# A change to a kernel

A Trainium2 kernel in raw Bass. Each change is traced through the code before it is run; then its result is given, and at the end why.

## The inputs

From the reference program:

~~~python
kernel_name = 'mk_prb_d1_jaxref_r4_09bffb'
_drawn_inputs = setup_inputs
def setup_inputs(seed: int=0):
    np.random.seed(seed)
    _w = jnp.asarray
    def _L0_attn_setup():
        import jax, jax.numpy as jnp
        import numpy as np
        import math
        N_EMBD = 512
        N_HEADS = 16
        HEAD_DIM = N_EMBD // N_HEADS
        CTX = 512
        def alibi_bias(seq_len: int, n_heads: int) -> jnp.ndarray:
            i = jnp.arange(seq_len)[:, None]
            j = jnp.arange(seq_len)[None, :]
            pos = jnp.where(j <= i, (j - i).astype(jnp.float32), 0.0)
            slopes = 2.0 ** (-8.0 / jnp.arange(1, n_heads + 1, dtype=jnp.float32))
            return slopes[:, None, None] * pos[None, :, :]
        def causal_mask(seq_len: int) -> jnp.ndarray:
            i = jnp.arange(seq_len)[:, None]
            j = jnp.arange(seq_len)[None, :]
            return jnp.where(j > i, -jnp.inf, 0.0).astype(jnp.float32)
        key = jax.random.key(seed)
        k_x, k_qkv, k_o = jax.random.split(key, 3)
        scale = 1.0 / math.sqrt(N_EMBD)
        x = jax.random.normal(k_x, (2, CTX, N_EMBD), dtype=jnp.float32)
        W_qkv = jax.random.normal(k_qkv, (N_EMBD, 3 * N_EMBD), dtype=jnp.float32) * scale
        W_o = jax.random.normal(k_o, (N_EMBD, N_EMBD), dtype=jnp.float32) * scale
        return {'x': x, 'W_qkv': W_qkv, 'W_o': W_o}
    _L0_attn_in = _L0_attn_setup()
    def _L0_ffn_setup():
        import jax, jax.numpy as jnp
        import numpy as np
        B, S, H, E = (4, 512, 512, 8)
        key = jax.random.key(seed)
        k_x, k_wg, k_w, k_b = jax.random.split(key, 4)
        x = jax.random.normal(k_x, (B, S, H), dtype=jnp.float32)
        wg = jax.random.normal(k_wg, (H, E), dtype=jnp.float32) * (1.0 / np.sqrt(H))
        W = jax.random.normal(k_w, (E, H, H), dtype=jnp.float32) * (1.0 / np.sqrt(H))
        b = jax.random.normal(k_b, (E, H), dtype=jnp.float32) * 0.01
        return {'x': x, 'wg': wg, 'W': W, 'b': b}
    _L0_ffn_in = _L0_ffn_setup()
    _d = {'L0_attn_x': _L0_attn_in['x'], 'L0_attn_W_qkv': _L0_attn_in['W_qkv'], 'L0_attn_W_o': _L0_attn_in['W_o'], 'L0_ffn_wg': _L0_ffn_in['wg'], 'L0_ffn_W': _L0_ffn_in['W'], 'L0_ffn_b': _L0_ffn_in['b']}
    _x0 = _d['L0_attn_x']
    _d['L0_attn_x'] = jax.random.normal(jax.random.fold_in(jax.random.key(seed), 1), (2, 2048, 512), dtype=_x0.dtype)
    del _x0
    return _d
def setup_inputs(seed=0):
    import zlib
    import numpy as np
    out = dict(_drawn_inputs(seed))
    spreads = {}
    factors = {'L0_ffn_b': 8.0}
    for name, (base, spread) in spreads.items():
        noise = np.random.default_rng([zlib.crc32(name.encode()), seed]).standard_normal(out[name].shape)
        drawn = base * np.exp(spread * noise) if base else spread * noise
        out[name] = jnp.asarray(drawn.astype(out[name].dtype))
    for name, factor in factors.items():
        out[name] = (out[name] * factor).astype(out[name].dtype)
    return out
~~~

## The kernel

This version passes the check below. Parts that the changes do not touch are left out, as marked.

~~~python
from contextlib import ExitStack
import numpy as np
import concourse.bass as bass
from concourse import mybir
from concourse.alu_op_type import AluOpType as ALU
F32 = mybir.dt.float32
F32R = mybir.dt.float32r
BF16 = mybir.dt.bfloat16
I32 = mybir.dt.int32
ACT = mybir.ActivationFunctionType
AX = mybir.AxisListType
P = 128
B, S, D = 2, 2048, 512
H, DH = 16, 32
E = 8
N = B * S
CH = 512
NCH = N // CH
TPC = CH // P
NT = N // P
KC = D // P
HG = P // DH
G = B * H // HG
GB = H // HG
QT = S // P
QC = S // CH
# ... lines 27 to 31 left out
SCALE = float(np.float32(1.0) / np.sqrt(np.float32(DH)))
SLOPES = [float(np.float32(2.0) ** (np.float32(-8.0) / np.float32(i))) for i in range(1, H + 1)]
ROW_ALIBI = 3 * DH
ROW_MAX = ROW_ALIBI + 2 * QC
ROWS = ROW_MAX + 2
AUG_ROWS = ROWS - ROW_ALIBI
SUB = DH
STEPS = CH // SUB
DIAG_ROWS = ROWS + STEPS
# ... lines 41 to 43 left out
MAX_UNITS = [(i, kc, hh) for i in range(QT) for kc in range(i // TPC + 1) for hh in range(HG)]
# ... lines 45 to 48 left out
for _r, (_c, _jb) in enumerate(ROUNDS):
# ... lines 50 to 54 left out
for _c, _sizes in LOT_SIZES.items():
    _off = [r for r, (c, jb) in enumerate(ROUNDS) if c == _c and jb < TPC * _c]
# ... lines 57 to 60 left out
QUAD_OF = {r: t for t, rounds in enumerate(QUAD_ROUNDS) for r in rounds}
# ... lines 62 to 67 left out
DIAG_OF = {r: n for n, r in enumerate(r for r in range(NR) if r not in QUAD_OF)}
NDIAG = len(DIAG_OF)
FIRST_SUM = [min(r for r, (cc, _) in enumerate(ROUNDS) if cc == c and (r not in QUAD_OF or r - 2 in QUAD_LAST))
             for c in range(QC)]
LAST_ROUND = [max(r for r, (cc, _) in enumerate(ROUNDS) if cc == c) for c in range(QC)]
UNIT, FOLD, TURN, SPLIT = "unit", "fold", "turn", "split"
OF_CHUNK = [[u for u, (i, _, _) in enumerate(MAX_UNITS) if i // TPC == c] for c in range(QC)]
def spread(events, rounds):
    n = len(rounds)
    return {r: events[len(events) * k // n:len(events) * (k + 1) // n] for k, r in enumerate(rounds)}
def units_of(dg, *chunks):
    return [(dg, UNIT, u) for c in chunks for u in OF_CHUNK[c]]
def plan(parts, chains):
    out = [[] for _ in range(NR)]
    for part in parts:
        for r, events in part.items():
            out[r] += events
    for dg, c, r in chains:
        out[r] = [(dg, FOLD, c), *out[r], (dg, TURN, c)]
        out[r + 1] = [(dg, SPLIT, c), *out[r + 1]]
# ... lines 88 to 92 left out
LATE = [(0, UNIT, u) for _, _, u in STREAM[RATE * (NR - AHEAD):]]
# ... lines 94 to 97 left out
PLAN_FIRST = plan([spread(units_of(0, 2), range(0, 9)), spread(units_of(0, 3), range(9, 21)),
                   spread(units_of(1, 0, 1, 2), range(21, NR - 2)), spread(EARLY[OF_CHUNK[3][0]:], range(NR - 2, NR))],
                  [(0, 1, 0), (0, 2, 9), (0, 3, 21), (1, 0, 24), (1, 1, 30), (1, 2, NR - 2)])
def max_banks(this, before, ahead):
    mine = [e for events in this for e in events if e[1] in (UNIT, TURN)]
    theirs = [e for events in before for e in events if e[1] in (UNIT, TURN)]
    out = {}
    for k, e in enumerate(mine):
# ... lines 106 to 109 left out
        elif theirs:
            dg, kind, n = theirs[len(theirs) - 1 - bank]
            last = (dg - ahead, kind, n)
# ... lines 113 to 118 left out
def visit(plan, r0):
    scores = [(j, (r, hh, None)) for j, (r, hh) in enumerate((r, hh) for r in (r0, r0 + 1) for hh in range(HG))]
    events = [e for r in (r0, r0 + 1) for e in plan[r] if e[1] in (UNIT, TURN)]
    maxima = [(k * len(scores) / len(events) + (-0.5 if k < M_BANKS else 0.5), (None, None, e)) for k, e in enumerate(events)]
    return [what for _, what in sorted(scores + maxima, key=lambda place: place[0])]
def plan_of(g, last):
    if last:
        return PLAN_LAST, BANKS_LAST
    if isinstance(g, int) and g == 0:
# ... lines 128 to 137 left out
class Memory:
    pass
def wait_past(eng, sem, count):
    if not isinstance(count, int) or count > 0:
# ... lines 142 to 146 left out
def prenorm_alibi_attention_plus_top1_experts(nc, x, w_qkv, w_o, w_g, w_e, b_e, out):
# ... lines 148 to 150 left out
    m.q_hi_d = nc.dram_tensor("q_hi_d", [G, P, S], F32).ap()
    m.q_lo_d = nc.dram_tensor("q_lo_d", [G, P, S], F32).ap()
    m.k_hi_d = nc.dram_tensor("k_hi_d", [G, P, S], F32).ap()
    m.k_lo_d = nc.dram_tensor("k_lo_d", [G, P, S], F32).ap()
    m.v_d = nc.dram_tensor("v_d", [N, D], F32).ap()
    m.xn_d = nc.dram_tensor("xn_d", [N, D], F32).ap()
    m.y_d = nc.dram_tensor("y_d", [G, P, S], F32).ap()
    m.slot_token_d = nc.dram_tensor("slot_token_d", [SLOT_TILES * P, 1], I32).ap()
    m.slot_y_d = nc.dram_tensor("slot_y_d", [SLOT_TILES * P, D], F32).ap()
    m.k_rows_d = nc.dram_tensor("k_rows_d", [AUG_ROWS, H, S], F32).ap()
    m.q_rows_d = nc.dram_tensor("q_rows_d", [AUG_ROWS, HG, S], F32).ap()
    m.steps_d = nc.dram_tensor("steps_d", [2, STEPS, CH], F32).ap()
    with ExitStack() as held:
        def sb(name, shape, dt):
            return held.enter_context(nc.sbuf_tensor(name, shape, dt))
        m.ident = sb("ident", [P, P], F32)
        m.mask_row = sb("mask_row", [P, CH], BF16)
        m.ones = sb("ones", [P, DH], F32)
# ... lines 169 to 180 stand in the diff
            m.wo_lo = right("wo_lo", [P, KC, D], F32R)
            m.yT = right("yT", [P, Y_BUFS, KC, CH], F32)
            run_experts(nc, m)
        combine(nc, m)
def project_and_route(nc, m):
    NQK = 2 * D // P
    NG = NQK + TPC
    BANKS = 4
    TURN_AT = {5: (0, 1), 6: (2, 3)}
    THIRDS = 3
    SPLIT_AT = {2: 1, 5: 2}
    NV = 12
    EIGHTS = P // H
    KEYS = S // EIGHTS
    with ExitStack() as c:
# ... lines 196 to 211 stand in the diff
        stats = sb("stats", [P, TPC, 6], F32)
        mean2 = sb("mean2", [P, TPC], F32)
        diff = sb("diff", [P, TPC], F32)
        spread = sb("spread", [P, TPC], F32)
        mean = sb("mean", [P, TPC], F32)
        diff_sq = sb("diff_sq", [P, TPC], F32)
        between = sb("between", [P, TPC], F32)
        var_eps = sb("var_eps", [P, TPC], F32)
        root = sb("root", [P, TPC], F32)
        inv = sb("inv", [P, TPC], F32)
        inv_sq = sb("inv_sq", [P, TPC], F32)
        near_one = sb("near_one", [P, TPC], F32)
        factor = sb("factor", [P, TPC], F32)
# ... lines 225 to 267 left out
        group_ps = pb("group_ps", [P, BANKS, CH], F32)
        trans_ps = pb("trans_ps", [P, 2, CH], F32)
        router_ps = pb("router_ps", [P, CH], F32)
        log_ps = pb("log_ps", [P, NT, 2 * E], F32)
        rank_ps, total_ps = (trans_ps[:, b, 0:NT * E].rearrange("p (n e) -> p n e", e=E) for b in (0, 1))
        x_loaded = [sem("x_loaded0"), sem("x_loaded1")]
        x_first = [sem(f"x_first{a}") for a in range(TPC - 1)]
        stats_done, var_done, root_done, xn_done = sem("stats_done"), sem("var_done"), sem("root_done"), sem("xn_done")
        xn_stored = [sem("xn_stored0"), sem("xn_stored1")]
        transposed, tr_hi_done, tr_lo_done = sem("transposed"), sem("tr_hi_done"), sem("tr_lo_done")
        router_done, router_copied = sem("router_done"), sem("router_copied")
        group_done, copied, lo_done = sem("group_done"), sem("copied"), sem("lo_done")
        hi_stored = [sem(f"hi_stored{i}") for i in range(BANKS)]
        lo_stored = [sem(f"lo_stored{i}") for i in range(BANKS)]
        v_stored = [sem("v_stored0"), sem("v_stored1")]
        w_loaded, wg_loaded = [sem(f"w_loaded{t}") for t in range(THIRDS)], sem("wg_loaded")
# ... lines 284 to 289 stand in the diff
            sem("made"), sem("logits_ready"), sem("shifted"), sem("exp_done"), sem("step_done"), sem("hot_ready"),
            sem("counted"))
        def is_first(ch):
            return isinstance(ch, int) and ch == 0
        def chunk_pairs(eng, body):
            body(0, 0, True)
            body(0, 1, True)
            with eng.Fori(1, NCH // 2 - 1) as i:
                body(i, 0, True)
                body(i, 1, True)
            body(NCH // 2 - 1, 0, True)
            body(NCH // 2 - 1, 1, False)
        with nc.Block() as block:
            @block.sync
            def _(sp):
                x_c = m.x.rearrange("(c a p) d -> c p a d", a=TPC, p=P)
                xn_c = m.xn_d.rearrange("(c a p) d -> c p a d", a=TPC, p=P)
                v_c = m.v_d.rearrange("(n p) d -> n p d", p=P)
                for a in range(TPC):
                    sp.dma_start(xt[:, 0, a], x_c[0][:, a]).then_inc(x_loaded[0] if a == TPC - 1 else x_first[a], 16)
                sp.dma_start(wg_f[:], m.w_g.rearrange("(k p) n -> p k n", p=P)).then_inc(wg_loaded, 16)
                w_k = m.w_qkv.rearrange("(k p) n -> p k n", p=P)
                for t in range(THIRDS):
# ... lines 313 to 318 stand in the diff
                    sp.wait_ge(xn_done, (ch + 1) * TPC)
                    sp.dma_start(xn_c[ch], xn[:, half]).then_inc(xn_stored[half], 16)
                    if not isinstance(i, int) or i < NCH // 2 - 1:
                        sp.dma_start(xt[:, half], x_c[ch + 2]).then_inc(x_loaded[half], 16)
                    for e in range(NQK):
                        hi_d, lo_d = (m.q_hi_d, m.q_lo_d) if e < NQK // 2 else (m.k_hi_d, m.k_lo_d)
                        g = batch * GB + e % GB
                        sp.wait_ge(copied, ch * NG + e + 1)
# ... lines 327 to 332 stand in the diff
                chunk_pairs(sp, body)
                for s in (*hi_stored, *lo_stored):
                    sp.wait_ge(s, 16 * NCH * NQK // BANKS)
                for s in v_stored:
# ... lines 337 to 342 stand in the diff
                    nc.gpsimd.memset(t[:], 0.0).then_inc(blank, 1)
                pool.wait_ge(blank, 2)
                nc.gpsimd.affine_select(out=m.ident[:], in_=m.ident[:], compare_op=ALU.not_equal, fill=1.0, base=0,
                                        pattern=[[-1, P]], channel_multiplier=1).then_inc(ident_done, 1)
                nc.gpsimd.affine_select(out=m.mask_row[:, CH - P:CH], in_=m.mask_row[:, CH - P:CH], compare_op=ALU.is_ge, fill=NEG, base=0,
                                        pattern=[[-1, P]], channel_multiplier=1)
                nc.gpsimd.memset(m.ones[:], 1.0)
                for h in range(H):
                    here = slice(h * EIGHTS, (h + 1) * EIGHTS)
                    nc.gpsimd.memset(cols_row[0:1, 0, here], SLOPES[h]).then_inc(cols_set, 1)
                    nc.gpsimd.memset(cols_row[0:1, 1, here], float(h * S)).then_inc(cols_set, 1)
                pool.wait_ge(cols_set, 2 * H)
                pool.dma_start(slope_col[:, 0:1], cols_row[0:1, 0, :]).then_inc(cols_loaded, 16)
                pool.dma_start(passed_col[:, 0:1], cols_row[0:1, 1, :]).then_inc(cols_loaded, 16)
# ... lines 357 to 383 left out
                pool.wait_ge(group_done, 1)
                pool.wait_ge(filled, 2)
                q_row, k_row = (t.rearrange("r h (s n) -> r (h s) n", n=KEYS) for t in (m.q_rows_d, m.k_rows_d))
                pool.wait_ge(step_made, 5)
                pool.dma_start(m.steps_d.rearrange("t r n -> r t n"), steps[:]).then_inc(rows_stored, 16)
                for r in (2 * QC, 2 * QC + 1):
                    pool.dma_start(k_row[r], one_f[:, 0:KEYS]).then_inc(rows_stored, 16)
                    pool.dma_start(q_row[r], zero_f[0:HG * EIGHTS, 0:KEYS]).then_inc(rows_stored, 16)
                for r in range(2 * QC):
                    for c in range(QC):
                        fill = one_f if c == r // 2 else zero_f
                        pool.dma_start(m.q_rows_d[r, :, c * CH:(c + 1) * CH], fill[0:HG, 0:CH]).then_inc(rows_stored, 16)
                for c in range(QC):
                    t = 3 + 4 * c
                    if c:
                        pool.wait_ge(alibi_stored, 32 * c)
# ... lines 400 to 407 left out
                    pool.dma_start(k_row[2 * c], sk_hi[:].bitcast(F32)).then_inc(alibi_stored, 16)
                    pool.dma_start(k_row[2 * c + 1], sk_lo[:].bitcast(F32)).then_inc(alibi_stored, 16)
# ... lines 410 to 412 left out
                pool.wait_ge(rows_stored, 16 * (5 + 2 * QC * QC))
                pool.wait_ge(alibi_stored, 32 * QC)
            @block.vector
            def _(dve):
                def norm(ch, i, half):
                    for a in range(TPC):
                        if isinstance(ch, int) and ch == 0 and a < TPC - 1:
                            dve.wait_ge(x_first[a], 16)
                        elif a == TPC - 1 or not (isinstance(ch, int) and ch == 0):
                            dve.wait_ge(x_loaded[half], 16 * (i + 1))
                        nc.vector.bn_stats(stats[:, a], xt[:, half, a]).then_inc(stats_done, 1)
# ... lines 424 to 434 left out
                    nc.vector.scalar_tensor_tensor(var_eps[:], spread[:], 1.0 / D, between[:], ALU.mult,
# ... lines 436 to 447 left out
                    wait_past(dve, xn_stored[half], 16 * i)
                    wait_past(dve, transposed, (ch - 1) * KC)
                    for a in range(TPC):
                        nc.vector.tensor_scalar(xn[:, half, a], xt[:, half, a], mean[:, a:a + 1], rstd[:, a:a + 1],
                                                ALU.subtract, ALU.mult).then_inc(xn_done, 1)
                def low_weights(t):
                    dve.wait_ge(w_hi_done, t + 1)
                    here = slice(t * D, (t + 1) * D)
                    nc.vector.tensor_tensor(w_lo[:, :, here], w_f[:, :, here], w_hi[:, :, here].bitcast(F32), ALU.subtract).then_inc(
                        w_lo_done, 1)
                def low_parts(ch, half, tiles=range(KC)):
                    for k in tiles:
                        dve.wait_ge(tr_hi_done, ch * KC + k + 1)
                        nc.vector.tensor_tensor(xT_lo[:, half, k], trans_ps[:, k % 2], xT_hi[:, half, k].bitcast(F32),
# ... lines 462 to 534 left out
                def body(i, half, more):
# ... lines 536 to 538 left out
                    for e in range(NQK):
# ... lines 540 to 545 left out
                        dve.wait_ge(copied, ch * NG + e + 1)
                        wait_past(dve, lo_stored[e % BANKS], 16 * (ch * (NQK // BANKS) + e // BANKS))
                        nc.vector.scalar_tensor_tensor(st_lo[:, e % BANKS], group_ps[:, e % BANKS],
                                                       SCALE if e < NQK // 2 else 1.0, st_hi[:, e % BANKS].bitcast(F32),
# ... lines 550 to 563 left out
            def _(act):
# ... lines 565 to 567 left out
                def high_weights(t):
                    act.wait_ge(w_loaded[t], 16)
                    here = slice(t * D, (t + 1) * D)
                    nc.scalar.activation(w_hi[:, :, here], w_f[:, :, here], ACT.Copy).then_inc(w_hi_done, 1)
                def high_parts(ch, half, tiles=range(KC)):
                    for k in tiles:
                        act.wait_ge(transposed, ch * KC + k + 1)
                        nc.scalar.activation(xT_hi[:, half, k], trans_ps[:, k % 2], ACT.Copy).then_inc(tr_hi_done, 1)
                def body(i, half, more):
# ... lines 577 to 582 left out
                    for e in range(NQK):
# ... lines 584 to 590 left out
                        act.wait_ge(group_done, ch * NG + e + 1)
                        wait_past(act, hi_stored[e % BANKS], 16 * (ch * (NQK // BANKS) + e // BANKS))
                        nc.scalar.activation(st_hi[:, e % BANKS], group_ps[:, e % BANKS], ACT.Copy,
                                             scale=SCALE if e < NQK // 2 else 1.0).then_inc(copied, 1)
                    for a in range(TPC):
                        act.wait_ge(group_done, ch * NG + NQK + a + 1)
                        wait_past(act, v_stored[a % 2], 16 * (ch * (TPC // 2) + a // 2))
                        nc.scalar.activation(st_v[:, a % 2], group_ps[:, (NQK + a) % BANKS], ACT.Copy).then_inc(copied, 1)
# ... lines 599 to 603 left out
            def _(pe):
                def transposes(ch, half, tiles=range(KC)):
                    pe.wait_ge(xn_done, (ch + 1) * TPC)
                    for k in tiles:
                        wait_past(pe, tr_lo_done, ch * KC + k - 1)
                        for a in range(TPC):
                            last = nc.tensor.transpose(trans_ps[:, k % 2, a * P:(a + 1) * P],
                                                       xn[:, half, a, k * P:(k + 1) * P], m.ident[:])
                        last.then_inc(transposed, 1)
                def body(i, half, more):
# ... lines 614 to 616 left out
                    for k in range(KC):
                        for part in (xT_hi, xT_lo):
                            last = nc.tensor.matmul(router_ps[:], wg_parts[:, k], part[:, half, k],
                                                    start=(k == 0 and part is xT_hi), stop=(k == KC - 1 and part is xT_lo))
                    last.then_inc(router_done, 1)
                    for n in range(NG):
                        if n in TURN_AT and more:
                            transposes(ch + 1, 1 - half, TURN_AT[n])
                        if is_first(ch) and n in (NQK // 2, NQK):
                            pe.wait_ge(w_lo_done, 2 if n < NQK else THIRDS)
                        if n == 1 and not more:
                            pe.wait_ge(router_copied, NCH)
# ... lines 629 to 631 left out
                        if n == NQK and not more:
# ... lines 633 to 635 left out
                        if n == 0:
                            wait_past(pe, copied, ch * NG)
                        elif n >= BANKS:
                            pe.wait_ge(lo_done, ch * NQK + n - BANKS + 1)
                        for k in range(KC):
                            for p, (x_part, w_part) in enumerate(((xT_hi, w_hi), (xT_lo, w_hi), (xT_hi, w_lo))):
                                if n < NQK:
                                    lhs, rhs = w_part[:, k, n * P:(n + 1) * P], x_part[:, half, k]
                                else:
                                    a = n - NQK
                                    lhs, rhs = x_part[:, half, k, a * P:(a + 1) * P], w_part[:, k, 2 * D:3 * D]
                                last = nc.tensor.matmul(group_ps[:, n % BANKS], lhs, rhs,
                                                        start=(k == 0 and p == 0), stop=(k == KC - 1 and p == 2))
                        last.then_inc(group_done, 1)
# ... lines 650 to 652 left out
                pe.wait_ge(w_lo_done, 1)
                chunk_pairs(pe, body)
def attend(nc, m):
    with ExitStack() as c:
        sb = lambda n, s, d: c.enter_context(nc.sbuf_tensor(n, s, d))
        pb = lambda n, s, d: c.enter_context(nc.psum_tensor(n, s, d))
        sem = lambda n: c.enter_context(nc.semaphore(n))
        q_aug, k_aug = m.q_aug, m.k_aug
        v_sb = sb("v_sb", [P, 2, QT, P], F32)
        probs = sb("probs_sb", [P, P_SLOTS, HG, CH], F32)
        quad_sum = sb("quad_sum", [P, 2, HG, CH], F32)
        part_max = sb("part_max", [P, QT * HG, QC], F32)
        neg_max = sb("neg_max", [P, P], F32)
        max_hi = sb("max_hi", [HG * TPC, 2, P], F32R)
        max_lo = sb("max_lo", [HG * TPC, 2, P], F32R)
        acc_sb = sb("acc_sb", [P, 2, 2, CH], F32)
        y_sb, den_sb = acc_sb[:, :, 0], acc_sb[:, :, 1]
        den_fold = sb("den_fold", [P, CH // DH], F32)
        score_ps = pb("score_ps", [P, S_BANKS, CH], F32)
        max_ps = pb("max_ps", [P, M_BANKS, CH], F32)
# ... lines 673 to 679 stand in the diff
        max_scored, max_taken = sem("max_scored"), sem("max_taken")
        max_blank, neg_done, max_turned, max_hi_done, max_lo_done = (
            sem("max_blank"), sem("neg_done"), sem("max_turned"), sem("max_hi_done"), sem("max_lo_done"))
        scored, exp_done, pv_done, added, quad_used = (
            sem("scored"), sem("probs_ready"), sem("pv_done"), sem("quad_added"), sem("quad_used"))
        experts_loaded = sem("experts_loaded")
        accs_left, inverted, y_done = sem("accs_left"), sem("inverted"), sem("y_done")
        token = sb("token", [P, NT], I32)
        cleared = sem("cleared")
        token_made, tokens_stored = sem("token_made"), sem("tokens_stored")
# ... lines 690 to 695 stand in the diff
            step(0, 0, True, False)
            for g in range(1, G - 1):
                step(g, g % 2, False, False)
            step(G - 1, 1, False, True)
        def base(eng, g, per_group):
            if isinstance(g, int):
                return g * per_group
            r = eng.alloc_register(f"base{nc.next_id()}")
            eng.reg_mov(r, g * per_group)
            return eng.snap(r, min_val=2 * per_group, max_val=G * per_group)
# ... lines 706 to 718 stand in the diff
                    if g == 1:
                        load_steps(half, here, loaded)
                def load_steps(half, here, loaded):
                    for aug, t in ((q_aug, 0), (k_aug, 1)):
                        for c in range(here.start, here.stop, CH):
                            sp.dma_start(aug[ROWS:DIAG_ROWS, half, :, c:c + CH].bitcast(F32),
                                         m.steps_d[t].unsqueeze(1).to_broadcast([STEPS, HG, CH])).then_inc(loaded, 16)
# ... lines 726 to 735 stand in the diff
                    v_bg = m.v_d.rearrange("(b j p) (g e) -> b g p j e", b=B, p=P, e=P)
                    sp.dma_start(v_sb[:, half], v_bg[g // GB, gb]).then_inc(v_loaded[half], 16)
                    if isinstance(g, int) and g == 0:
                        load_qk(g, half, slice(S - CH, S), aug_loaded[half])
                        load_steps(half, slice(CH, S), steps_loaded)
                def max_rows(g, cc, half):
                    n, here = g * QC + cc, slice(cc * CH, (cc + 1) * CH)
                    sp.wait_ge(max_lo_done, n + 1)
                    for row, part in ((ROW_MAX, max_hi), (ROW_MAX + 1, max_lo)):
                        for hh in range(HG):
                            sp.dma_start(q_aug[row:row + 1, half, hh, here].bitcast(F32),
                                         part[hh * TPC:(hh + 1) * TPC, cc % 2].bitcast(F32)).then_inc(max_rows_loaded[cc % 2], 16)
                def step(g, half, first, last):
                    if first:
                        max_rows(g, 1, half)
                    elif not last:
                        load(g + 1, 1 - half)
                    else:
                        sp.wait_ge(pv_done, g * NR)
                        for e in range(E):
# ... lines 756 to 761 stand in the diff
                        max_rows(g + 1, 0, 1 - half)
                        max_rows(g + 1, 1, 1 - half)
                        max_rows(g + 1, 2, 1 - half)
                        return
                    max_rows(g, 3, half)
                    if not last:
                        max_rows(g + 1, 0, 1 - half)
                    if not last:
                        max_rows(g + 1, 1, 1 - half)
                    if not last:
                        max_rows(g + 1, 2, 1 - half)
                load(0, 0)
                groups(sp, step)
# ... lines 775 to 778 left out
            def _(pool):
# ... lines 780 to 782 left out
                pieces = {r: range(min(NT, LOT * k), min(NT, LOT * (k + 1))) for k, r in enumerate(SUMMED_OR_CLEARED[QC + 2:])}
# ... lines 784 to 830 left out
            def _(dve):
                nc.vector.memset(neg_max[:], 0.0).then_inc(max_blank, 1)
                dve.wait_ge(max_blank, 1)
                part = part_max[:].rearrange("p (h i) k -> p h i k", h=HG)
# ... lines 835 to 845 left out
                def fold(g, cc, units):
                    n = g * QC + cc
                    dve.wait_ge(max_taken, units + (OF_CHUNK[cc][-1] + 1))
                    wait_past(dve, max_turned, n)
                    nc.vector.tensor_reduce(neg_max[:, 0:HG * TPC].rearrange("p (h i) -> p h i", h=HG),
                                            part[:, :, cc * TPC:(cc + 1) * TPC, 0:cc + 1], AX.X, ALU.max,
# ... lines 852 to 856 left out
                def maxima(events, banks, g, units):
                    for dg, kind, n in events:
                        if kind == UNIT:
                            take_max(n, banks[dg, kind, n][0], units[dg])
                        elif kind == FOLD:
                            fold(g + dg, n, units[dg])
                        elif kind == SPLIT:
                            low_rows(g + dg, n, banks[dg, TURN, n][0])
                def invert(g, cc, k):
# ... lines 866 to 870 left out
                    elif k == 1:
                        dve.wait_ge(inverted, n * INVERT_STEPS + 1)
                        nc.vector.reciprocal(den_fold[:], den_sb[:, cc % 2].rearrange("p (s d) -> p s d", d=DH)[:, :, 0]).then_inc(
                            inverted, 1)
                    else:
                        dve.wait_ge(inverted, n * INVERT_STEPS + 2)
                        nc.vector.transpose(den_sb[:, cc % 2].rearrange("p (s d) -> p s d", d=DH),
                                            den_fold[:].unsqueeze(2).to_broadcast([P, CH // DH, DH])).then_inc(inverted, 1)
# ... lines 879 to 892 left out
            def _(act):
                def maxima(events, banks, g):
                    for dg, kind, n in events:
                        if kind == SPLIT:
                            act.wait_ge(max_turned, (g + dg) * QC + n + 1)
                            wait_past(act, max_rows_loaded[n % 2], MAX_ROWS * ((g + dg) * (QC // 2) + n // 2))
                            nc.scalar.activation(max_hi[:, n % 2], max_ps[0:HG * TPC, banks[dg, TURN, n][0], 0:P],
# ... lines 900 to 907 left out
                def step(g, half, first, last):
                    events, banks = plan_of(g, last)
                    units, rounds, adds = base(act, g, NSU), base(act, g, NR), base(act, g, ADDS)
                    for r, (cc, jb) in enumerate(ROUNDS):
# ... lines 912 to 933 left out
                for row, part in ((ROW_MAX, max_hi), (ROW_MAX + 1, max_lo)):
                    for hh in range(HG):
                        act.dma_start(q_aug[row:row + 1, 0, hh, 0:CH].bitcast(F32),
                                      part[hh * TPC:(hh + 1) * TPC, 0].bitcast(F32)).then_inc(max_rows_loaded[0], 16)
# ... lines 938 to 941 left out
            def _(pe):
                def bank_free(event, g, taken):
                    if event:
                        dg, kind, n = event
                        if kind == UNIT:
                            pe.wait_ge(max_taken, taken[dg] + (n + 1))
                        else:
                            pe.wait_ge(max_lo_done, (g + dg) * QC + n + 1)
                def max_unit(half, u, bank):
                    i, kc, hh = MAX_UNITS[u]
                    w = min(CH, (i + 1) * P - kc * CH)
                    nc.tensor.matmul(max_ps[:, bank, 0:w], q_aug[0:ROW_MAX, half, hh, i * P:(i + 1) * P],
                                     k_aug[0:ROW_MAX, half, hh, kc * CH:kc * CH + w], start=True, stop=True).then_inc(max_scored, 1)
                def maxima(events, banks, g, half, taken):
# ... lines 956 to 963 stand in the diff
                        bank_free(earlier, g, taken)
                        if kind == UNIT:
                            max_unit((half + dg) % 2, n, bank)
                        else:
                            pe.wait_ge(neg_done, (g + dg) * QC + n + 1)
                            nc.tensor.transpose(max_ps[:, bank, 0:P], neg_max[:], m.ident[:]).then_inc(max_turned, 1)
                def score_unit(half, r, hh, first, exps):
                    cc, jb = ROUNDS[r]
                    off = max(0, jb - TPC * cc) * P
                    u = r * HG + hh
                    back, e = earlier_user(u, S_BANKS, NSU)
                    if not (first and back):
                        pe.wait_ge(exp_done, exps + (e + 1 - back * NSU))
                    rows = slice(0, DIAG_ROWS if r in DIAG_OF else ROWS)
                    nc.tensor.matmul(score_ps[:, u % S_BANKS, off:CH], k_aug[rows, half, hh, jb * P:(jb + 1) * P],
                                     q_aug[rows, half, hh, cc * CH + off:(cc + 1) * CH], start=True, stop=True).then_inc(scored, 1)
                def quad_product(t, start, adds):
                    for hh in range(HG):
                        pe.wait_ge(added, adds + (added_by(QUAD_LAST[t]) - HG + hh + 1))
                        last = nc.tensor.matmul(den_ps[hh * DH:(hh + 1) * DH, :], m.ones[:], quad_sum[:, t % 2, hh],
# ... lines 984 to 996 left out
                def row_sums(g, r, exps, adds):
# ... lines 998 to 1002 left out
                    if r not in QUAD_OF:
                        for hh in range(HG):
                            nc.tensor.matmul(den_ps[hh * DH:(hh + 1) * DH, off:CH], m.ones[:],
                                             probs[:, r % P_SLOTS, hh, off:CH], start=r == FIRST_SUM[cc], stop=r == LAST_ROUND[cc])
                def value_products(g, half, r, exps):
                    cc, jb = ROUNDS[r]
                    off = max(0, jb - TPC * cc) * P
                    if not has_row_sums(r):
                        probs_of(g, r, exps)
                    for hh in range(HG):
                        last = nc.tensor.matmul(y_ps[hh * DH:(hh + 1) * DH, off:CH],
                                                v_sb[:, half, jb, hh * DH:(hh + 1) * DH],
                                                probs[:, r % P_SLOTS, hh, off:CH], start=jb == 0, stop=r == LAST_ROUND[cc])
# ... lines 1016 to 1022 stand in the diff
                    plan, banks = plan_of(g, last)
                    for r0 in range(0, NR + 2, 2):
                        for r, hh, event in visit(plan, r0) if r0 < NR else ():
                            if event:
                                maxima([event], banks, g, half, taken)
                                continue
                            if ROUNDS[r][1] == 0 and hh == 0:
                                cc = ROUNDS[r][0]
                                pe.wait_ge(max_rows_loaded[cc % 2], MAX_ROWS * (g * (QC // 2) + cc // 2 + 1))
                            if first and hh == 0 and ROUNDS[r] == (1, TPC):
                                pe.wait_ge(steps_loaded, STEP_ROWS * (QC - 1))
                            score_unit(half, r, hh, first, exps)
                        for r in (r0 - 2, r0 - 1) if r0 else ():
# ... lines 1036 to 1042 stand in the diff
def run_experts(nc, m):
    with ExitStack() as c:
        sb = lambda n, s, d: c.enter_context(nc.sbuf_tensor(n, s, d))
        pb = lambda n, s, d: c.enter_context(nc.psum_tensor(n, s, d))
        sem = lambda n: c.enter_context(nc.semaphore(n))
        wT_hi, wT_lo = (t[:].rearrange("p a h n -> p (a h n)").rearrange("p (e k d) -> p e k d", e=E, k=KC)
                        for t in (m.q_aug, m.k_aug))
        w_nat = [m.w_nat[:, 1, e] for e in range(E // 2)] + [m.w_nat[:, 0, e] for e in range(E // 2)]
        w_order = [*range(E // 2, E), *range(E // 2)]
        bias_all = sb("bias_all", [P, E, D], F32)
        rows = sb("rows", [P, 2, D], F32)
        rT_hi = sb("rT_hi", [P, 2, KC, P], F32R)
        rT_lo = sb("rT_lo", [P, 2, KC, P], F32R)
        y_rows = sb("y_rows", [P, 2, D], F32)
        turn_ps = pb("turn_ps", [P, 8, D], F32)
# ... lines 1058 to 1069 left out
        def is_tile(j, n):
            return isinstance(j, int) and j == n
# ... lines 1072 to 1078 left out
        with nc.Block() as block:
# ... lines 1080 to 1156 left out
            def _(pe):
# ... lines 1158 to 1174 left out
                def body(j, i, half, more):
# ... lines 1176 to 1182 left out
                    for k in range(KC):
                        for p, (r_part, w_part) in enumerate(((rT_hi, wT_hi), (rT_lo, wT_hi), (rT_hi, wT_lo))):
# ... lines 1185 to 1191 left out
def combine(nc, m):
    BUFS = 4
    with ExitStack() as c:
        sb = lambda n, s, d: c.enter_context(nc.sbuf_tensor(n, s, d))
        pb = lambda n, s, d: c.enter_context(nc.psum_tensor(n, s, d))
        sem = lambda n: c.enter_context(nc.semaphore(n))
        yT_hi = sb("yT_hi", [P, 2, KC, CH], F32R)
        yT_lo = sb("yT_lo", [P, 2, KC, CH], F32R)
        x_sb = sb("x_sb", [P, BUFS, TPC, D], F32)
        e_sb = sb("e_sb", [P, BUFS, TPC, D], F32)
        r_sb = sb("r_sb", [P, TPC, D], F32)
        o_sb = sb("o_sb", [P, 2, TPC, D], F32)
        attn_ps = pb("attn_ps", [P, 2 * TPC, D], F32)
# ... lines 1205 to 1210 left out
        with nc.Block() as block:
# ... lines 1212 to 1214 left out
            def _(sp):
# ... lines 1216 to 1224 left out
                for ch in range(NCH):
                    if ch + BUFS - 1 < NCH:
                        load_x(ch + BUFS - 1)
                    if ch + Y_BUFS + 1 < NCH:
# ... lines 1229 to 1231 left out
                for s in out_stored:
                    sp.wait_ge(s, 16 * NCH // 2)
            @block.gpsimd
            def _(pool):
                for ch in range(NCH):
# ... lines 1237 to 1243 left out
            def _(act):
                for ch in range(NCH):
# ... lines 1246 to 1251 left out
            def _(dve):
# ... lines 1253 to 1259 left out
                for ch in range(NCH):
# ... lines 1261 to 1272 left out
                    if ch + 2 < NCH:
                        low_part(ch + 2)
            @block.tensor
            def _(pe):
                for ch in range(NCH):
                    for a in range(TPC):
                        n = ch * TPC + a
                        wait_past(pe, added, n + 1 - 2 * TPC)
                        for k in range(KC):
                            if a == 0:
                                pe.wait_ge(yT_lo_done, ch * KC + k + 1)
                            for p, (y_part, w_part) in enumerate(((yT_hi, m.wo_hi), (yT_lo, m.wo_hi), (yT_hi, m.wo_lo))):
# ... lines 1285 to 1287 left out
def kernel(**inputs):
# ... lines 1289 to 1293 left out
    for name in names:
        a = np.ascontiguousarray(inputs[name])
        arrays[f"in_{name}"] = a
        args.append(nc.dram_tensor(f"in_{name}", a.shape, mybir.dt.from_np(a.dtype), kind="ExternalInput").ap())
    args.append(nc.dram_tensor("out_rows", (B, S, D), F32, kind="ExternalOutput").ap())
# ... lines 1299 to 1301 left out
~~~

## The check

Each version is built for the chip and then run in the instruction-level simulator with its race detector on. The run must end, and the outputs must be finite and agree with the reference within bounds. A version can fail by a data race, a semaphore race, a deadlock, NaN or inf, wrong values, a read of memory that it has not written, or a refusal by the build. The simulator fills memory that was never written with NaN and refuses most reads of bytes that still belong to an earlier tile. The race detector takes semaphore waits and drains, with what follows from them, as order. Queue order serves between TensorE's matmuls and transposes, except in the row-tile case below; on another engine it does not order a compute instruction's write after an earlier compute instruction's read, whatever the distance. It also counts as data races, when nothing orders them, two engines on one PSUM bank and 32-partition quadrant, reads included; two matmuls from different row tiles of one tiling mode into one bank and quadrant; and two Pool instructions in which different Q7 cores both read or both write the same 16 partitions, the cores being counted from each operand's start partition. A wait on an engine's compute instruction covers its earlier compute instructions. Most reads of SBUF or PSUM bytes last written under another tensor's name are refused, padding included.

## Change 1, to the kernel above

~~~diff
--- before.py
+++ after.py
@@ -169,12 +169,14 @@
         m.slot_cell = sb("slot_cell", [P, NT], I32)
         m.gate = sb("gate", [P, NT], F32)
         m.tile_expert = sb("tile_expert", [1, SLOT_TILES + 1], I32)
+        with nc.sbuf_tensor("q_aug", [P, 2, HG, S], F32R) as m.q_aug:
+            with nc.sbuf_tensor("k_aug", [P, 2, HG, S], F32R) as m.k_aug:
+                pass
         project_and_route(nc, m)
         with ExitStack() as c:
             with nc.sbuf_tensor("w_nat", [P, 2, E, KC, D], F32) as m.w_nat:
                 pass
-            m.q_aug = c.enter_context(nc.sbuf_tensor("q_aug", [P, 2, HG, S], F32R))
-            m.k_aug = c.enter_context(nc.sbuf_tensor("k_aug", [P, 2, HG, S], F32R))
+            c.enter_context(nc.sbuf_tensor("aug_space", [P, 2, 2, HG, S], F32R))
             attend(nc, m)
             right = lambda n, s, d: held.enter_context(nc.sbuf_tensor(n, s, d, side="right"))
             m.wo_hi = right("wo_hi", [P, KC, D], F32R)
@@ -196,16 +198,17 @@
         sb = lambda n, s, d: c.enter_context(nc.sbuf_tensor(n, s, d))
         pb = lambda n, s, d: c.enter_context(nc.psum_tensor(n, s, d))
         sem = lambda n: c.enter_context(nc.semaphore(n))
+        q_early, k_early = m.q_aug[:, 0], m.k_aug[:, 0]
         w_f = sb("w_f", [P, KC, 3 * D], F32)
+        xt = sb("xt", [P, 2, TPC, D], F32)
         w_hi = sb("w_hi", [P, KC, 3 * D], F32R)
+        xn = sb("xn", [P, 2, TPC, D], F32)
+        xT = sb("xT", [P, 2, 2, KC, CH], F32R)
+        xT_hi, xT_lo = xT[:, :, 0], xT[:, :, 1]
         w_lo = sb("w_lo", [P, KC, 3 * D], F32R)
         wg_f = sb("wg_f", [P, KC, E], F32)
         wg_parts = sb("wg_parts", [P, KC, P], F32R)
         logT = sb("logT", [2 * E, N], F32)
-        xt = sb("xt", [P, 2, TPC, D], F32)
-        xn = sb("xn", [P, 2, TPC, D], F32)
-        xT_hi = sb("xT_hi", [P, 2, KC, CH], F32R)
-        xT_lo = sb("xT_lo", [P, 2, KC, CH], F32R)
         st_hi = sb("st_hi", [P, BANKS, CH], F32R)
         st_lo = sb("st_lo", [P, BANKS, CH], F32R)
         st_v = sb("st_v", [P, 2, D], F32)
@@ -284,6 +287,7 @@
         w_hi_done, w_lo_done, wg_done = sem("w_hi_done"), sem("w_lo_done"), sem("wg_done")
         blank, ident_done, cols_set, cols_loaded, filled, tables = (
             sem("blank"), sem("ident_done"), sem("cols_set"), sem("cols_loaded"), sem("filled"), sem("tables"))
+        q_preloaded, k_preloaded = sem("q_preloaded"), sem("k_preloaded")
         step_made = sem("step_made")
         rows_stored, zeros_stored, alibi_stored = sem("rows_stored"), sem("zeros_stored"), sem("alibi_stored")
         made, logits_ready, shifted, exp_done, step_done, hot_ready, counted = (
@@ -313,6 +317,25 @@
                     sp.dma_start(w_f[:, :, t * D:(t + 1) * D], w_k[:, :, t * D:(t + 1) * D]).then_inc(w_loaded[t], 16)
                     if t == 0:
                         sp.dma_start(xt[:, 1], x_c[1]).then_inc(x_loaded[1], 16)
+                first_keys = slice(0, 2 * CH)
+                def preload(aug, sources, rows_d, loaded):
+                    for part, d in enumerate(sources):
+                        sp.dma_start(aug[part * DH:(part + 1) * DH, :, first_keys].bitcast(F32),
+                                     d[0].rearrange("(h d) n -> d h n", d=DH)[:, :, first_keys]).then_inc(loaded, 16)
+                    sp.dma_start(aug[ROW_ALIBI:ROWS, :, first_keys].bitcast(F32), rows_d[:, :, first_keys]).then_inc(loaded, 16)
+                def preload_queries():
+                    sp.wait_ge(w_lo_done, THIRDS)
+                    for t in (*hi_stored, *lo_stored):
+                        sp.wait_ge(t, 16 * (NCH // 2) * NQK // BANKS)
+                    sp.wait_ge(rows_stored, 16 * (5 + 2 * QC * QC))
+                    sp.wait_ge(alibi_stored, 32 * QC)
+                    preload(q_early, (m.q_hi_d, m.q_hi_d, m.q_lo_d), m.q_rows_d, q_preloaded)
+                def preload_keys():
+                    sp.wait_ge(xn_stored[0], 16 * NCH // 2)
+                    sp.wait_ge(xn_stored[1], 16 * NCH // 2)
+                    sp.wait_ge(transposed, NCH * KC)
+                    sp.wait_ge(group_done, (NCH - 1) * NG)
+                    preload(k_early, (m.k_hi_d, m.k_lo_d, m.k_hi_d), m.k_rows_d[:, 0:HG], k_preloaded)
                 def body(i, half, more):
                     ch = 2 * i + half
                     batch, cc = i // (QC // 2), (i % (QC // 2)) * 2 + half
@@ -327,6 +350,11 @@
                         sp.dma_start(hi_d[g, :, bass.ts(cc, CH)], st_hi[:, e % BANKS].bitcast(F32)).then_inc(hi_stored[e % BANKS], 16)
                         sp.wait_ge(lo_done, ch * NQK + e + 1)
                         sp.dma_start(lo_d[g, :, bass.ts(cc, CH)], st_lo[:, e % BANKS].bitcast(F32)).then_inc(lo_stored[e % BANKS], 16)
+                        if isinstance(i, int) and i == NCH // 2 - 1 and e == 1:
+                            if half == 0:
+                                preload_queries()
+                            else:
+                                preload_keys()
                     for a in range(TPC):
                         sp.wait_ge(copied, ch * NG + NQK + a + 1)
                         sp.dma_start(v_c[ch * TPC + a], st_v[:, a % 2]).then_inc(v_stored[a % 2], 16)
@@ -337,6 +365,8 @@
                     sp.wait_ge(s, 16 * NCH * TPC // 2)
                 for s in xn_stored:
                     sp.wait_ge(s, 16 * NCH // 2)
+                for s in (q_preloaded, k_preloaded):
+                    sp.wait_ge(s, 16 * 4)
             @block.gpsimd
             def _(pool):
                 for t in (m.ident, m.mask_row):
@@ -673,7 +703,7 @@
         acc_ps = pb("acc_ps", [P, 2, CH], F32)
         y_ps, den_ps = acc_ps[:, 0], acc_ps[:, 1]
         aug_loaded = [sem("aug_loaded0"), sem("aug_loaded1")]
-        first_loaded = [sem(f"first_loaded{cc}") for cc in range(QC - 1)]
+        first_loaded = [sem("first_steps_loaded"), sem("first_third_loaded")]
         v_loaded = [sem("v_loaded0"), sem("v_loaded1")]
         max_rows_loaded = [sem("max_rows_loaded0"), sem("max_rows_loaded1")]
         y_stored = [sem("y_stored0"), sem("y_stored1")]
@@ -690,6 +720,7 @@
         AUG = 16 * 8
         FIRST_AUG = AUG, AUG + 16 * 2 * QC
         STEP_ROWS = 16 * 2
+        EARLY_PARTS, LATE_PARTS = (0, 1), (2,)
         steps_loaded = sem("steps_loaded")
         MAX_ROWS = 16 * 2 * HG
         def groups(eng, step):
@@ -706,13 +737,17 @@
         with nc.Block() as block:
             @block.sync
             def _(sp):
-                def load_qk(g, half, here, loaded):
-                    gb = g % GB
-                    for part, (kk, qq) in enumerate(((m.k_hi_d, m.q_hi_d), (m.k_lo_d, m.q_hi_d), (m.k_hi_d, m.q_lo_d))):
+                def load_parts(g, half, here, loaded, parts):
+                    for part in parts:
+                        kk, qq = ((m.k_hi_d, m.q_hi_d), (m.k_lo_d, m.q_hi_d), (m.k_hi_d, m.q_lo_d))[part]
                         rows = slice(part * DH, (part + 1) * DH)
                         for aug, d in ((k_aug, kk), (q_aug, qq)):
                             sp.dma_start(aug[rows, half, :, here].bitcast(F32),
                                          d[g].rearrange("(h d) n -> d h n", d=DH)[:, :, here]).then_inc(loaded, 16)
+                def load_qk(g, half, here, loaded):
+                    gb = g % GB
+                    load_parts(g, half, here, loaded, () if g == 1 else EARLY_PARTS)
+                    load_parts(g, half, here, loaded, LATE_PARTS)
                     sp.dma_start(k_aug[ROW_ALIBI:ROWS, half, :, here].bitcast(F32),
                                  m.k_rows_d.rearrange("r (g h) n -> g r h n", h=HG)[gb][:, :, here]).then_inc(loaded, 16)
                     sp.dma_start(q_aug[ROW_ALIBI:ROWS, half, :, here].bitcast(F32), m.q_rows_d[:, :, here]).then_inc(loaded, 16)
@@ -726,10 +761,8 @@
                 def load(g, half):
                     wait_past(sp, pv_done, (g - 1) * NR)
                     if isinstance(g, int) and g == 0:
-                        for cc in range(QC - 1):
-                            load_qk(g, half, slice(cc * CH, (cc + 1) * CH), first_loaded[cc])
-                            if cc == 0:
-                                load_steps(half, slice(0, CH), first_loaded[0])
+                        load_steps(half, slice(0, CH), first_loaded[0])
+                        load_qk(g, half, slice(2 * CH, 3 * CH), first_loaded[1])
                     else:
                         load_qk(g, half, slice(0, S), aug_loaded[half])
                     gb = g % GB
@@ -756,6 +789,7 @@
                             sp.dma_start(m.w_nat[:, 1 - e // (E // 2), e % (E // 2)], m.w_e[e].rearrange("(k p) n -> p k n", p=P)).then_inc(
                                 experts_loaded, 16)
                     if first:
+                        load_parts(g + 1, 1 - half, slice(0, S), aug_loaded[1 - half], EARLY_PARTS)
                         max_rows(g, 2, half)
                         load(g + 1, 1 - half)
                         max_rows(g, 3, half)
@@ -956,8 +990,6 @@
                     for dg, kind, n in events:
                         if (dg, kind, n) == (1, UNIT, 0):
                             pe.wait_ge(aug_loaded[1 - half], FIRST_AUG[1 - half] + AUG * ((g + 1) // 2))
-                        if isinstance(g, int) and g == 0 and (dg, kind, n) == (0, UNIT, OF_CHUNK[1][0]):
-                            pe.wait_ge(first_loaded[1], AUG)
                         if isinstance(g, int) and g == 0 and (dg, kind, n) == (0, UNIT, OF_CHUNK[QC - 1][0]):
                             pe.wait_ge(aug_loaded[0], FIRST_AUG[0])
                         bank, earlier = banks[dg, kind, n]
@@ -1016,7 +1048,8 @@
                     last.then_inc(pv_done, 1)
                 def step(g, half, first, last):
                     if first:
-                        pe.wait_ge(first_loaded[2], AUG)
+                        pe.wait_ge(first_loaded[0], STEP_ROWS)
+                        pe.wait_ge(first_loaded[1], AUG)
                     pe.wait_ge(v_loaded[half], 16 * (g // 2 + 1))
                     exps, adds = base(pe, g, NSU), base(pe, g, ADDS)
                     taken = base(pe, g, NMU), None if last else base(pe, g + 1, NMU)
@@ -1036,7 +1069,6 @@
                             if has_row_sums(r):
                                 row_sums(g, r, exps, adds)
                             value_products(g, half, r, exps)
-                pe.wait_ge(first_loaded[0], AUG + STEP_ROWS)
                 events = [e for e in PLAN_BEFORE[0] if e[1] in (UNIT, TURN)]
                 maxima(events, BANKS_BEFORE, 0, 0, (0, None))
                 groups(pe, step)
~~~

### Trace

1. The hunks, in order.
- Hunks 1 and 2: `q_aug` and `k_aug` are allocated and released before `project_and_route`. Later `aug_space` [P,2,2,HG,S] reserves the range in place of the two old allocations.
- Hunk 3: `q_early`, `k_early` are half 0 of each. The buffer order becomes `w_f, xt, w_hi, xn, xT, w_lo`; `xT_hi`, `xT_lo` become views of one tensor `xT`.
- Hunk 4: semaphores `q_preloaded`, `k_preloaded`.
- Hunks 5 and 6: `preload_queries` in chunk 6 and `preload_keys` in chunk 7, after `e == 1`, columns 0:1024.
- Hunk 7: final waits for 64 on both.
- Hunks 8 and 9: two `first_loaded` semaphores; `EARLY_PARTS`, `LATE_PARTS`.
- Hunks 10 to 12: `load_parts`; group 0 loads only steps and columns 1024:1536 on `first_loaded`; group 1's parts 0 and 1 are loaded at the start of `if first`.
- Hunks 13 to 15: TensorE waits on `first_loaded` are removed or moved.

2. Addresses, in KiB per partition from the first free byte, if allocation stacks in order as the released `w_nat` alias requires. `q_aug` is 2·4·2048·4 B = 64: half 0 at 0–32, half 1 at 32–64. `k_aug` half 0 is at 64–96. Head hh of a half starts at 8·hh; columns 0:1024 take its first 4.
Projection buffers: `w_f` 0–24, `xt` 24–40, `w_hi` 40–64, `xn` 64–80, `xT` 80–112 (half 0 at 80–96, half 1 at 96–112), `w_lo` 112–136. The sizes sum as before, and `aug_space` is 128, the same as the two tensors it replaces.
`q_early` writes 0–4, 8–12, 16–20 (`w_f`) and 24–28 (`xt[:, 0]`, tiles 0 and 1). `k_early` writes 64–68 (`xn[:, 0]`), 72–76 (`xn[:, 1]`), 80–84 (`xT_hi[:, 0]`), 88–92 (`xT_lo[:, 0]`).

3. Query preload against `w_f`. Readers are `high_weights` and `low_weights`; `low_weights(t)` waits `w_hi_done >= t + 1`, so `sp.wait_ge(w_lo_done, THIRDS)` covers both readers and the loads. Closed.

4. Query preload against `xt[:, 0]`. In chunk 6 (i = 3, half 0) the body opens with `sp.wait_ge(xn_done, (ch + 1) * TPC)` = 28, the last VectorE read of `xt[:, 0]`, which followed `x_loaded[0] >= 64`. The guard `i < NCH // 2 - 1` issues no further load at i = 3. `xt[:, 1]` at 32–40 is untouched.

5. DRAM sources. Group 0 columns 0:1024 come from chunks 0 and 1. The wait is `16 * 4 * 8 // 4` = 128 per bank: 8 stores, chunks 0 to 3 at two per chunk. Can later increments fill 128? ScalarE waits `hi_stored[e % BANKS] >= 16 * (ch * 2 + e // 4)` before each copy, and the store waits `copied`, so one store per semaphore is in flight. At chunk 6, `e == 1`, the queue has passed `copied`/`lo_done` for chunk 6, whose waits were 192 on banks 0 and 1; banks 2 and 3 had 176 awaited in chunk 5. 128 is a value that ScalarE and VectorE also wait for at ch = 4. `rows_stored` 16·37 (1 + 4 + 32 DMAs) and `alibi_stored` 128 are the totals that Pool awaits. Pool's printed condition is `group_done >= 1`, so no cycle forms. The keys' sources ride on the same waits, earlier in this queue.

6. Key preload against `xn`. Chunk 7 issues its `xn` store at the top of the body, so both `xn_stored` reach `16 * 8 // 2` = 64. `transposed >= 32` covers all transposes; those of chunk 7 run in chunk 6 at `TURN_AT`. Reachable and sufficient.

7. Key preload against `xT[:, 0]`. TensorE's last readers are chunk 6's matmuls: `group_done >= 7 * 12` = 84 is its last group. Writers `high_parts`/`low_parts` of chunk 6 precede those matmuls. Chunk 7 reads half 1 at 96–112, outside the written ranges; this is what the interleaved `xT` buys. With `more` false no transposes for a chunk 8 are made. Lines for the routing code are left out; the printed names there (`logT`, `log_ps`) lie outside these ranges.

8. Shapes. `aug[part*32:(part+1)*32, :, first_keys]` is [32,4,1024], matching `d h n`. ROW_ALIBI = 96, ROWS = 106; `q_rows_d` and `k_rows_d[:, 0:HG]` give [10,4,1024]. The part order q: hi, hi, lo and k: hi, lo, hi matches `load_parts`. All sides are F32, so no cast is asked of the SP queue. Four DMAs give 64 each, awaited in full before the block ends, so the data has landed under the names `q_aug`/`k_aug` before `attend`.

9. Names. Every attention read is under `q_aug`/`k_aug`, which now alias `aug_space`; nothing writes under `aug_space`. Group 0 columns 0:1024 come from the preload, 1024:1536 and 1536:2048 from `load_qk`, rows 106:122 from `load_steps`. Do later projection writes land on preloaded bytes? Steps 3 to 7 show no writer of those ranges remains. `v_sb` and the rest start at 128 as before.

10. Removed TensorE waits.
- `first_loaded[0] >= AUG + STEP_ROWS` before `PLAN_BEFORE`: those events are max units, reading rows `0:ROW_MAX` only. Chunk 0 and 1 units read q and k columns below 1024, all preloaded. `PLAN_FIRST` starts with chunk 2 units and folds chunk 1 at round 0, so earlier events are chunks 0 and 1; the definition is left out.
- `first_loaded[1]` before chunk 1 units: replaced by the preload.
- Step rows: `step(first)` now waits `first_loaded[0] >= 32` (two DMAs, q and k, one chunk) before any score unit, and `first_loaded[1] >= 128` (6 + 2 DMAs) before chunk 2 units. Both are full totals.
- ScalarE's DMA into `q_aug[ROW_MAX.., 0, hh, 0:CH]` overwrites rows 104 and 105, written by the preload in the earlier block. `max_rows(0, 1, 0)` is the same case. `max_rows(0, 2, 0)` follows `max_lo_done`, behind TensorE's `first_loaded[1]` wait.

11. Group 1. `load_parts(1, 1, 0:S, aug_loaded[1], (0, 1))` issues 4 DMAs; `load_qk` with g == 1 issues 2 + 2 and `load_steps` 2·4 = 8. Total 16 DMAs = 256 = `FIRST_AUG[1]` = 128 + 128. TensorE waits `FIRST_AUG[1] + AUG * (1 // 2)` = 256. The next increments (g = 3) come after `pv_done >= 2 * NR`, so 256 is met only by these. Half 1 has no earlier user in `attend`, and `load(1, 1)` waited for 0 before as well, so the early issue skips nothing. All g are Python integers, so `g == 1` is decided at build time; g = 0 and g ≥ 2 load all three parts. `aug_loaded[0]`: 128 from columns 1536:2048, unchanged.

12. `run_experts` reads `w_nat` and writes `wT_hi`/`wT_lo` through `q_aug`/`k_aug` at the same addresses as before, since `w_nat`, `aug_space` and the early `q_aug` all start at the first free byte after `tile_expert`. One fewer semaphore in `attend`, two more in the projection.

13. No printed line yields a fault. The riskiest new access is the key preload over `xn` and `xT[:, 0]` while chunk 7 computes; `sp.wait_ge(group_done, (NCH - 1) * NG)` with the `xn_stored` and `transposed` waits closes it. Residual risk lies in omitted routing lines and in the use of released handles. The version should pass.

Verdict before the run: it passes the check (chance of passing: 77 in 100).

### Result

The version passed the check. It also gave the right result on a Trainium2 chip.

## Why change 1 passed

A near version read memory that it had not written, or went out of bounds:

~~~text
RuntimeError: Attempt to read data for sbuf tensor q_aug (id: 84) accessed memory that's potentially conflicting with
  - aug_early (line 172, 
~~~

From that version to this one:

~~~diff
--- before.py
+++ after.py
@@ -170,12 +170,12 @@
         m.gate = sb("gate", [P, NT], F32)
         m.tile_expert = sb("tile_expert", [1, SLOT_TILES + 1], I32)
-        with nc.sbuf_tensor("aug_early", [P, 3, HG, S], F32R) as m.aug_early:
-            pass
+        with nc.sbuf_tensor("q_aug", [P, 2, HG, S], F32R) as m.q_aug:
+            with nc.sbuf_tensor("k_aug", [P, 2, HG, S], F32R) as m.k_aug:
+                pass
         project_and_route(nc, m)
         with ExitStack() as c:
             with nc.sbuf_tensor("w_nat", [P, 2, E, KC, D], F32) as m.w_nat:
                 pass
-            m.q_aug = c.enter_context(nc.sbuf_tensor("q_aug", [P, 2, HG, S], F32R))
-            m.k_aug = c.enter_context(nc.sbuf_tensor("k_aug", [P, 2, HG, S], F32R))
+            c.enter_context(nc.sbuf_tensor("aug_space", [P, 2, 2, HG, S], F32R))
             attend(nc, m)
             right = lambda n, s, d: held.enter_context(nc.sbuf_tensor(n, s, d, side="right"))
@@ -199,5 +199,5 @@
         pb = lambda n, s, d: c.enter_context(nc.psum_tensor(n, s, d))
         sem = lambda n: c.enter_context(nc.semaphore(n))
-        q_early, k_early = m.aug_early[:, 0], m.aug_early[:, 2]
+        q_early, k_early = m.q_aug[:, 0], m.k_aug[:, 0]
         w_f = sb("w_f", [P, KC, 3 * D], F32)
         xt = sb("xt", [P, 2, TPC, D], F32)
~~~

The change preloads group 0's first 1024 columns during the projection, into bytes that attention later reads. The fragile place is the tensor name under which those bytes are written. The rule comes from the check: most reads of SBUF or PSUM bytes last written under another tensor's name are refused.

The near version wrote the preload through `m.aug_early[:, 0], m.aug_early[:, 2]`, and `attend` read the bytes through a `q_aug` allocated afterwards. The addresses agree if allocation stacks in order: `aug_early[:, 2]` starts at 64 KiB, like `k_aug[:, 0]`. The names do not, and the message names that pair: a read of `q_aug` conflicting with `aug_early`. The first such read is likely the first `max_unit` matmul; the message does not name it.

This version allocates and releases `q_aug` and `k_aug` before `project_and_route`. `q_early, k_early = m.q_aug[:, 0], m.k_aug[:, 0]` makes writer and reader one tensor, while `aug_space` only holds the 128 KiB and no printed line reads or writes it.

The overwrite of projection buffers is ordered by `sp.wait_ge(w_lo_done, THIRDS)`, `xn_done`, both `xn_stored` at 64, `transposed` at 32 and `group_done` at 84. The near version was refused for the name alone, so it would likely give right values on a chip (not run).

The trace in hindsight. Steps 8 and 9 decided it: the preload lands under `q_aug`/`k_aug`, the names that attention reads. Step 5's numbers recount as correct: the wait is `16 * (ch * 2 + e // 4)`, which gives 176 at ch = 5 for e = 6, 7 (banks 2 and 3) and 192 at ch = 6 for e = 0, 1. Step 1 misnumbers the hunks: the diff has 14, not 15, since what it calls hunks 1 and 2 is one hunk. Step 10 calls the `PLAN_BEFORE` events max units, but the printed filter also admits `TURN` events; those read `neg_max` and `ident`, so the conclusion stands. Step 2 assumed stacked allocation; steps 7 and 10 rested on left-out routing lines and the unseen `PLAN_BEFORE`. The pass settles these doubts, and the use of released handles, for the check.

To carry over. When a change preloads data into SBUF bytes that a later phase reads through an alias, check that the early write and the later read use the same tensor name, not only the same address, and that every earlier user of those bytes is waited out.
